# A change to a kernel

A Trainium2 kernel in Tile. Each change is traced through the code before it is run; then its result is given, and at the end why.

## The inputs

From the reference program:

~~~python
kernel_name = 'mk_seq_preln_d4_jaxref_r8_f404c4'
~~~

The reference program's inputs, by name, type and shape:

~~~text
L0_attn_x: float32 [8, 512, 128]
L0_attn_Wq: float32 [128, 128]
L0_attn_gq: float32 [128]
L0_attn_bq: float32 [128]
L0_attn_Wk: float32 [128, 128]
L0_attn_gk: float32 [128]
L0_attn_bk: float32 [128]
L0_attn_Wv: float32 [128, 128]
L0_attn_gv: float32 [128]
L0_attn_bv: float32 [128]
L0_attn_Wp: float32 [128, 128]
L0_attn_bp: float32 [128]
L0_ffn_Wm: float32 [128, 128]
L0_ffn_bm: float32 [128]
L0_ffn_expert_emb: float32 [16, 16]
L0_ffn_W1: float32 [16, 16, 64]
L0_ffn_b1: float32 [16, 64]
L0_ffn_W2: float32 [16, 64, 16]
L0_ffn_b2: float32 [16, 16]
L0_ffn_Wo: float32 [128, 128]
L0_ffn_bo: float32 [128]
L1_attn_w_qkv: float32 [384, 128]
L1_attn_w_out: float32 [128, 128]
L1_ffn_index_b: int32 [256]
L1_ffn_index_t: int32 [256]
L1_ffn_sw1: float32 [64, 128]
L1_ffn_sb1: float32 [64]
L1_ffn_sw2: float32 [64, 128]
L1_ffn_sb2: float32 [64]
L1_ffn_sw3: float32 [128, 64]
L1_ffn_sb3: float32 [128]
L1_ffn_s_ln_g: float32 [64]
L1_ffn_s_ln_b: float32 [64]
L1_ffn_sg_w: float32 [1, 128]
L1_ffn_sg_b: float32 [1]
L1_ffn_eg_w: float32 [8, 128]
L1_ffn_eg_b: float32 [8]
L1_ffn_exp_bias: float32 [8]
L1_ffn_ew1: float32 [8, 64, 128]
L1_ffn_eb1: float32 [8, 64]
L1_ffn_ew2: float32 [8, 64, 128]
L1_ffn_eb2: float32 [8, 64]
L1_ffn_ew3: float32 [8, 128, 64]
L1_ffn_eb3: float32 [8, 128]
L1_ffn_sel_ln_g: float32 [64]
L1_ffn_sel_ln_b: float32 [64]
L2_attn_q_w: float32 [16, 64, 128]
L2_attn_q_b: float32 [16, 1, 64]
L2_attn_k_w: float32 [16, 64, 128]
L2_attn_k_b: float32 [16, 1, 64]
L2_attn_v_w: float32 [16, 64, 128]
L2_attn_v_b: float32 [16, 1, 64]
L2_attn_l_w: float32 [128, 1024]
L2_attn_l_b: float32 [1, 128]
L2_ffn_expert_weights: float32 [1024, 2]
L2_ffn_expert_indices: int32 [1024, 2]
L2_ffn_w1_A: float32 [512, 128]
L2_ffn_w1_B: float32 [512, 512]
L2_ffn_w2_A: float32 [512, 512]
L2_ffn_w2_B: float32 [512, 128]
L3_attn_W1: float32 [128, 128]
L3_attn_W2: float32 [128, 128]
L3_attn_bias: float32 [128]
L3_attn_embeddings_table: float32 [21, 128]
L3_ffn_w_gate: float32 [352, 128]
L3_ffn_w_up: float32 [352, 128]
L3_ffn_w_down: float32 [128, 352]
~~~

## The kernel

This version passes the check below. Parts that the changes do not touch are left out, as marked.

~~~python
from types import SimpleNamespace
from contextlib import ExitStack, contextmanager
import numpy as np
import concourse.bacc as bacc
import concourse.bass as bass
import concourse.tile as tile
from concourse import mybir
from concourse.bass_utils import run_bass_kernel_spmd
F32 = mybir.dt.float32
I32 = mybir.dt.int32
U32 = mybir.dt.uint32
# ... lines 12 to 17 stand in the diff
TB = 512
J = TB // P
NT = NB * J
EPS = 1e-5
def _constants():
    p = np.arange(P)
    ident = np.eye(P)
    mask8 = p[:, None] // 8 == p[None, :] // 8
    mask16 = p[:, None] // 16 == p[None, :] // 16
    parts = {
        "ident": ident,
        "mask8": mask8,
        "mask16": mask16,
        "half16": (p[:, None] // 16) % 2 == np.arange(2)[None, :],
        "half64": p[:, None] // 64 == np.arange(2)[None, :],
# ... lines 33 to 41 left out
def _layout(w):
    parts = _constants()
    late = ("ident", "iota8", "iota512")
    blobs = {"c": {k: parts.pop(k) for k in late}, "ce": parts}
    blobs["a0"] = {
        "wq": w["L0_attn_Wq"].T,
        "wk": w["L0_attn_Wk"].T,
        "wv": w["L0_attn_Wv"].T,
        "wp": w["L0_attn_Wp"].T,
# ... lines 51 to 53 left out
    blobs["f0"] = {
# ... lines 55 to 60 left out
        "b2": np.tile(w["L0_ffn_b2"].T, (8, 1)),
# ... lines 62 to 77 left out
    blobs["a2"] = {
# ... lines 79 to 81 left out
        "qb": w["L2_attn_q_b"].reshape(8, P).T,
        "kb": w["L2_attn_k_b"].reshape(8, P).T,
# ... lines 84 to 97 left out
    blobs["l3w"] = {
# ... lines 99 to 101 left out
        "down": w["L3_ffn_w_down"],
# ... lines 103 to 108 left out
    blobs["bc"] = {
# ... lines 110 to 113 left out
        "vb": w["L2_attn_v_b"].reshape(1, 1024),
        "lb": w["L2_attn_l_b"].reshape(1, D),
        "bp": w["L0_attn_bp"][None, :],
        "bo": w["L0_ffn_bo"][None, :],
# ... lines 118 to 120 left out
def _joined(blobs):
    arrays, spans = {}, {}
    for blob, parts in blobs.items():
        at, spans[blob] = 0, {}
# ... lines 125 to 127 left out
        arrays[blob] = np.ascontiguousarray(np.concatenate(list(parts.values()), 1))
    return arrays, spans
def body(ctx, tc, dram, spans, x_in, ib, it, ic, ei, out):
    nc = tc.nc
    const = ctx.enter_context(tc.tile_pool(name="const", bufs=1))
    resid = ctx.enter_context(tc.tile_pool(name="resid", bufs=1))
    stat = ctx.enter_context(tc.tile_pool(name="stat", bufs=3))
    norm = ctx.enter_context(tc.tile_pool(name="norm", bufs=2))
    banks = {}
    @contextmanager
    def psum(tags):
        with tc.tile_pool(
            name="psum", bufs=1, space=bass.MemoryType.PSUM, reuse_waits="tile"
# ... lines 141 to 143 left out
    def bank2():
        return banks["pool"].tile([P, 2, TB], F32, tag="two", name="ps2", bufs=banks["tags"]["two"])
    def bank3():
        return banks["pool"].tile([P, 3, TB], F32, tag="three", name="ps3", bufs=banks["tags"]["three"])
    def bank(tag="one"):
        if tag == "one" and "own" in banks:
            return banks["own"]
        return banks["pool"].tile([P, TB], F32, tag=tag, name="ps1", bufs=banks["tags"][tag])
    early = ExitStack()
    first = early.enter_context(tc.tile_pool(name="first", bufs=1))
    def load(blob, engine, pool=const):
        rows, cols = dram[blob].shape
# ... lines 156 to 158 left out
    x = [resid.tile([P, J, D], F32, tag=f"x{b}", name=f"x{b}") for b in range(NB)]
    c = load("c", nc.scalar)
    c.update(load("ce", nc.scalar, first))
    for b in range(NB):
        nc.sync.dma_start(x[b], x_in[b * TB : (b + 1) * TB, :].rearrange("(j p) d -> p j d", p=P))
    a0 = load("a0", nc.scalar, first)
    rows = load("rows", nc.scalar, first)
    n_bc = dram["bc"].shape[1]
    bc_t = const.tile([P, n_bc], F32, tag="blob_bc", name="blob_bc")
    nc.sync.dma_start(bc_t, dram["bc"].partition_broadcast(P))
    bc = {k: bc_t[:, lo:hi] for k, (lo, hi) in spans["bc"].items()}
    f0 = load("f0", nc.scalar, first)
    l1 = load("l1", nc.sync, first)
    idx_bc = first.tile([P, 2, 256], I32, tag="idx_bc", name="idx_bc")
    idx_col = first.tile([P, 2, 2], I32, tag="idx_col", name="idx_col")
    for k, src in enumerate((ib, it)):
        nc.sync.dma_start(idx_bc[:, k, :], src.partition_broadcast(P))
# ... lines 176 to 179 left out
    f2, a2 = {}, {}
# ... lines 181 to 183 left out
    half = const.tile([P, 64], F32, tag="half", name="half")
    nc.vector.memset(half, -0.5)
    turn = [0]
    def evacuate(dst, src):
        turn[0] ^= 1
        if turn[0]:
            nc.scalar.copy(dst, src)
        else:
            nc.vector.tensor_copy(dst, src)
    def rstd_(t, var):
        nc.gpsimd.tensor_scalar(t, var, EPS, None, ALU.add)
        nc.gpsimd.tensor_tensor(t, t, half[:, : t.shape[-1]], ALU.pow)
    def mm(out_, lhs, rhs, start=True, stop=True):
        nc.tensor.matmul(out_, lhs, rhs, start=start, stop=stop)
    def by_token(terms, bias, width=D, tiles=J, by=None):
        ps = bank()
        pv = ps[:, : tiles * width].rearrange("p (j n) -> p j n", j=tiles)
        n = len(terms)
        for j in range(tiles):
            for i, (lhs, rhs) in enumerate(terms):
                last = bias is None and j == tiles - 1 and i == n - 1
                mm(pv[:, j, :], lhs(j), rhs, start=(j == 0 and i == 0), stop=last)
        if bias is not None:
            n = bias.shape[0]
            mm(
                pv,
                ones if by is None else by,
                bias.unsqueeze(1).to_broadcast([n, tiles, width]),
# ... lines 212 to 214 left out
        return pv
    def add_to_residual(b, pv):
        nc.vector.tensor_tensor(x[b], x[b], pv, ALU.add)
    def cols(t, j):
        return t[:, j * P : (j + 1) * P]
    def layer0():
        with ExitStack() as st:
            once = st.enter_context(tc.tile_pool(name="f0c", bufs=1))
# ... lines 223 to 226 left out
            h = once.tile([P, NB, TB], F32, tag="h", name="h")
            acc = once.tile([P, NB, TB], F32, tag="acc", name="acc")
            depth = once.tile([P, NB, TB], F32, tag="depth", name="depth")
            gates = [tc.dram_tile([P, TB], F32, name=f"gates{b}") for b in range(NB)]
            G = J * 8
            wide = [P, G, 16]
# ... lines 233 to 265 left out
            def stats(b):
                l0[b]["by"] = stats_of(x[b], J)
            def scale(b):
# ... lines 269 to 283 left out
            def project(b):
                for k, name in enumerate(("wv", "wq", "wk")):
                    ps = bank()
                    mm(ps, a0[name], l0[b]["xt"])
                    nc.scalar.copy(hs[k][:, b, :], ps)
                    nc.vector.bn_stats(bst[k][:, b, :], ps)
# ... lines 290 to 346 left out
            def choice(b):
                d, ex = by_expert(depth, b), by_expert(acc, b)
                place, top, sm = small("place"), small("top"), small("sm")
                eq, one, left = big("eq"), big("one"), big("left")
# ... lines 351 to 389 left out
            with (
                tc.tile_pool(name="a0h", bufs=1) as hp,
                tc.tile_pool(name="a0", bufs=2) as ap,
# ... lines 393 to 438 left out
            wp = st.enter_context(tc.tile_pool(name="f0", bufs=2))
            def spread(b, k):
                gs = wp.tile([P, 4, TB], F32, tag="gs", name="gs", bufs=3)
                src = gates[b].rearrange("(h k e) t -> k h e t", h=8, k=4)[k]
# ... lines 443 to 448 left out
            def first_half(b, e):
# ... lines 450 to 458 left out
                bias = f0["b1"][:, e : e + 1]
# ... lines 460 to 462 left out
            def second_half(b, e, hm, gs):
                po = bank()
# ... lines 465 to 525 left out
            with tc.manual_schedule():
# ... lines 527 to 550 left out
                def first(n):
# ... lines 552 to 600 left out
    def scaled(dst, src, by, n, j0=0):
        nb, rs = by
        for j in range(j0, n):
            nc.scalar.activation(
# ... lines 605 to 607 left out
                bias=nb[:, j : j + 1],
                scale=rs[:, j : j + 1],
            )
    t = [{} for _ in range(NB)]
    def stats(b):
        t[b]["by"] = stats_of(x[b], J)
    def scale(b, part=(0, J)):
# ... lines 615 to 617 left out
    def turned(pool, tag, src, bufs=2):
        ps = bank()
# ... lines 620 to 651 left out
        ps = bank()
# ... lines 653 to 657 left out
    def put_rows(b, pool, engine, tag=None):
        put = pool.tile([P, 4 if tag else 2, TB], F32, tag=tag or "put", name="put")
# ... lines 660 to 665 left out
        ps = bank()
# ... lines 667 to 676 left out
    def layer1():
        with tc.tile_pool(name="l1", bufs=2) as wp, tc.tile_pool(name="l1c", bufs=1) as once:
# ... lines 679 to 689 left out
            def project_q(b):
                pq = bank()
# ... lines 692 to 696 left out
            def project_kv(b):
                pk = bank2()
# ... lines 699 to 722 left out
            def attend(b):
                po = bank2()
# ... lines 725 to 732 left out
                pv = po[:, :, :288].rearrange("p a (j n) -> p a j n", j=2)
# ... lines 734 to 750 left out
            def output(b):
                ot = t[b]["ot"]
                add_to_residual(b, by_token([(lambda j: cols(ot, j), l1["wout"])], None))
# ... lines 754 to 764 left out
            def gated(z, pv, n):
                s = wp.tile([P, J, 64], F32, tag="s", name="s")
                nc.scalar.activation(s[:, :n, :], pv[:, :, :64], AF.Tanh, scale=0.5)
                def rest_of_it():
                    nc.vector.scalar_tensor_tensor(
                        s[:, :n, :], s[:, :n, :], 1.0, pv[:, :, :64], ALU.add, ALU.mult
                    )
                    nc.vector.scalar_tensor_tensor(
                        z, s[:, :n, :], 0.5, pv[:, :, 64:], ALU.mult, ALU.mult
                    )
                return rest_of_it
            def f_product(b):
                fxt = t[b]["fxt"]
                pv = by_token([(lambda j: cols(fxt, j), l1["sw12"])], bc["sb12"], by=top_row)
# ... lines 779 to 796 left out
            def z_turned(zn, i, n, by_vector=False):
# ... lines 798 to 806 left out
                nc.scalar.activation(
# ... lines 808 to 810 left out
                    bias=l1["slb"][:64],
                    scale=l1["slg"][:64],
# ... lines 813 to 815 left out
            def z_out(b):
                zt = zts[b % 2]
                pv = by_token([(lambda j: cols(zt, j), l1["sw3"][:65])], None)
                scaled_add(b, pv, rest)
            def z_out_by_three(b):
                zt = zts[b % 2]
                pv = by_token([(lambda j: cols(zt, j), l1["sw3"][:65])], None)
# ... lines 823 to 837 left out
                    c_["row", m] = row = once.tile([P, D], F32, tag=f"row{m}", name="row")
# ... lines 839 to 841 left out
            def chosen_products():
# ... lines 843 to 845 left out
                    nc.tensor.transpose(cols(ps, m), c_["row", m], ident)
# ... lines 847 to 859 left out
                for m in range(2):
                    two = c_["two"][m]
# ... lines 862 to 869 left out
            def chosen_gates():
                sc = c_["sc"]
                wide = [P, 2, 8]
                biased = once.tile(wide, F32, tag="biased", name="biased")
                c_["one"] = one = once.tile(wide, F32, tag="one", name="one")
# ... lines 875 to 878 left out
                bias = bc["exp_bias"].unsqueeze(1).to_broadcast(wide)
# ... lines 880 to 882 left out
                    at = wp.tile([P, 8], U32, tag="at", name="at")
# ... lines 884 to 896 left out
            def chosen_select():
                for m in range(2):
                    two, s = c_["two"][m], c_["s", m]
# ... lines 900 to 902 left out
                    one = c_["one"][:, m, :].unsqueeze(2).to_broadcast([P, 8, 64])
# ... lines 904 to 936 left out
            def chosen_spread():
                zn = c_["zn"]
                for m in range(2):
                    c_["ze", m] = ze = wp.tile([P, 8, 64], F32, tag="ze", name="ze")
                    nc.vector.tensor_tensor(
                        ze,
                        zn[:, m, :].unsqueeze(1).to_broadcast([P, 8, 64]),
                        c_["pick"][:, m, :].unsqueeze(2).to_broadcast([P, 8, 64]),
                        ALU.mult,
                    )
            def chosen_turn():
                z_turned(c_["zn"][:, 2:, :], 2, 2)
                pts = c_["pts"] = []
                for m in range(2):
                    pt = bank()
# ... lines 952 to 954 left out
                    zte = wp.tile([P, TB], F32, tag="zte", name="zte")
                    (nc.vector.tensor_copy if m else nc.scalar.copy)(zte, pt)
                    pts.append(zte)
            def chosen_shared_out():
                pv = by_token([(lambda j: cols(zts[2], j), l1["sw3"][:65])], None, tiles=2)
                for m in range(2):
                    nc.vector.tensor_scalar(
                        val[:, m, :], pv[:, m, :], c_["mix"][:, 0, m : m + 1], None, ALU.mult
                    )
            def chosen_products_out():
                pts = c_["pts"]
                c_["po"] = po = bank()
                for m in range(2):
                    pom = po[:, m * D : (m + 1) * D]
# ... lines 969 to 983 left out
            def chosen_out():
                po = c_["po"][:, : 2 * D].rearrange("p (m d) -> p m d", m=2)
                nc.vector.tensor_tensor(val, val, po, ALU.add)
# ... lines 987 to 991 left out
            def chosen_put_product():
                c_["pv"] = put_product(c_["put"])
            def chosen_put():
                scaled_add(0, c_["pv"], inv)
            stages = (
                (f_stats, -3),
                (turn_, 0),
                (lambda b: scale(b, (0, 3 if b > 2 else J)), 1),
# ... lines 1000 to 1002 left out
                (stats, 2),
# ... lines 1004 to 1008 left out
                (output, -2),
                (k_map, 0),
                (lambda b: b > 2 and scale(b, (3, J)), 1),
# ... lines 1012 to 1017 left out
            with tc.manual_schedule():
                nc.scalar.activation(
                    stat.tile([P, J], F32, tag="nb", name="nb")[:, :1], half[:, :1], AF.Exp
# ... lines 1021 to 1032 left out
                for b in range(1, NB):
# ... lines 1034 to 1036 left out
                for i in range(NB):
                    for f, lag in stages:
                        if 0 <= i + lag < NB and (f, i) != (turn_, 0):
# ... lines 1040 to 1042 left out
                output(6)
# ... lines 1044 to 1050 left out
                output(7)
# ... lines 1052 to 1057 left out
                c_["put"] = put_rows(0, wp, nc.vector)
# ... lines 1059 to 1082 left out
                t[5]["gated"]()
# ... lines 1084 to 1088 left out
                t[6]["gated"]()
# ... lines 1090 to 1093 left out
                t[7]["gated"]()
# ... lines 1095 to 1117 left out
                nc.gpsimd.tensor_tensor(
                    x[0], x[0], bc["lb"].unsqueeze(1).to_broadcast([P, J, D]), ALU.add
# ... lines 1120 to 1123 left out
    def fp4_scale(pool, src, blocks, bufs=1, room=None):
        shape = [P, blocks, 16]
        room = room or blocks
        s3 = src.rearrange("p (n k) -> p n k", k=16)
        sc = pool.tile([P, room], F32, tag=f"fsc{room}", name="fsc", bufs=bufs)[:, :blocks]
        rc = pool.tile([P, room], F32, tag=f"frc{room}", name="frc", bufs=bufs)[:, :blocks]
        a = pool.tile([P, room, 16], F32, tag=f"fa{room}", name="fa", bufs=bufs)[:, :blocks, :]
# ... lines 1131 to 1135 left out
        nc.vector.tensor_tensor(a, s3, rc.unsqueeze(2).to_broadcast(shape), ALU.mult)
        return sc, a
    def fp4_round(pool, dst, sc, a, blocks, room=None):
# ... lines 1139 to 1141 left out
        nc.vector.tensor_scalar(
            m.bitcast(I32), a.bitcast(I32), 0x7F800000, None, ALU.bitwise_and
        )
        nc.vector.tensor_scalar(m, m, 1.0, 1.5 * 2.0**22, ALU.max, ALU.mult)
        nc.vector.tensor_tensor(a, a, m, ALU.add)
        nc.vector.tensor_tensor(a, a, m, ALU.subtract)
        nc.gpsimd.tensor_tensor(
            dst.rearrange("p (n k) -> p n k", k=16),
            a,
            sc.unsqueeze(2).to_broadcast(shape),
            ALU.mult,
        )
    wt = {}
    gates2 = tc.dram_tile([8, 2, TB], F32, name="gates2")
    def late():
# ... lines 1157 to 1163 stand in the diff
            def hook(frame, kind):
                for f in steps.pop((frame, kind), ()):
                    f()
            def norm_steps(b, dst, bias=None, part=(0, J)):
                t = {}
                tiles = range(*part)
                js = slice(*part)
                def stats():
                    s6 = stat.tile([P, J, 6], F32, tag="s6", name="s6")
                    t["mv"] = mv = stat.tile([P, J, 2], F32, tag="mv", name="mv")
                    t["rs"] = rs = stat.tile([P, J], F32, tag="rs", name="rs")
                    for j in tiles:
                        nc.vector.bn_stats(s6[:, j, :], x[b][:, j, :])
                    for j in tiles:
# ... lines 1178 to 1182 left out
                def scale():
                    rs, nb = t["rs"], t["nb"]
                    t["xn"] = xn = norm.tile([P, J, D], F32, tag="xn", name="xn")
                    for j in tiles:
                        nc.scalar.activation(
                            xn[:, j, :],
                            x[b][:, j, :],
                            AF.Identity,
                            bias=nb[:, j : j + 1],
                            scale=rs[:, j : j + 1],
                        )
                    if bias is not None:
                        nc.gpsimd.tensor_tensor(
                            x[b][:, js, :],
                            x[b][:, js, :],
                            bc[bias].unsqueeze(1).to_broadcast([P, len(tiles), D]),
                            ALU.add,
                        )
                def turn_():
                    ps = bank()
# ... lines 1203 to 1205 left out
                return stats, scale, turn_, t
            def new_xt(b):
                def make():
                    xts[b] = wp.tile([P, TB], F32, tag="xt", name="xt")
                    return xts[b]
                return make
            def values(n):
                if n < N:
                    b, cc = divmod(n, 8)
                    ps = bank("c")
                    pv = ps.rearrange("p (j n) -> p j n", j=J)
                    for j in range(J):
                        mm(
                            pv[:, j, :],
                            cols(xts[b], j),
                            cols(a2["v"], cc),
# ... lines 1222 to 1242 stand in the diff
                    sm = wp.tile([P, J, 2], F32, tag="sm", name="sm")
                    vs = wp.tile([P, J, 2, 64], F32, tag="vs", name="vs")
                    exs[n] = ex, sm, vs
                ex, sm, vs = exs[n]
                tiles = (2 * half, 2 * half + 1)
                made = {}
                for kt in tiles:
                    ps = bank2()
                    for i in range(2):
                        r = slice(64 * i, 64 * (i + 1))
                        for m in range(2):
                            at_ = kt * P + 64 * m
                            mm(ps[64 * m : 64 * (m + 1), i, :], k[r, at_ : at_ + 64], q[r, :])
                    nm = wp.tile([P, 2], F32, tag="nm", name="nm", bufs=4)
                    nc.vector.tensor_reduce(nm, ps, AX.X, ALU.max, negate=True)
                    made[kt] = ps, nm
                for kt in tiles:
                    ps, nm = made[kt]
                    ex[kt] = wp.tile([P, 2, TB], F32, tag="ex", name="ex", bufs=7)
                    for i in range(2):
                        nc.scalar.activation(
                            ex[kt][:, i, :],
                            ps[:, i, :],
                            AF.Exp,
                            bias=nm[:, i : i + 1],
                            accum_out=sm[:, kt, i : i + 1],
                        )
                    if kt == tiles[0]:
                        between()
            def weigh(n, half):
                ex, sm, vs = exs[n]
                tiles = slice(2 * half, 2 * half + 2)
                nc.vector.reciprocal(sm[:, tiles, :], sm[:, tiles, :])
                nc.gpsimd.tensor_tensor(
                    vs[:, tiles, :, :],
                    vs_[n][:, tiles, :].rearrange("p j (i n) -> p j i n", i=2),
                    sm[:, tiles, :].unsqueeze(3).to_broadcast([P, 2, 2, 64]),
                    ALU.mult,
                )
            def context(n):
                ex, sm, vs = exs.pop(n)
                ps = bank("c")
# ... lines 1285 to 1293 left out
                ct = wp.tile([P, TB], F32, tag="ct", name="ct")
                nc.scalar.copy(ct, ps)
                return ct
            def output(n, ct):
                b, cc = divmod(n, 8)
                if cc == 0:
                    outs[b] = bank("o")
                for j in range(J):
                    mm(
                        cols(outs[b], j),
                        cols(ct, j),
                        cols(a2["l"], cc),
                        start=(cc == 0 and j == 0),
                        stop=(cc == 7 and j == J - 1),
                    )
                if cc == 7 and n < N - 1:
                    add_to_residual(b, outs[b].rearrange("p (j d) -> p j d", j=J))
# ... lines 1311 to 1313 left out
            def fetch(b):
                ges[b] = lp.tile([P, 4, TB], F32, tag="ge", name="ge")
                for i in range(2):
                    nc.sync.dma_start(
                        ges[b][64 * i : 64 * (i + 1), :, :],
                        gates2.rearrange("(c i) b t -> i b c t", i=2)[i, b]
                        .unsqueeze(0)
                        .to_broadcast([64, 4, TB]),
                    )
            def experts(b, xt, meanwhile):
                cg = lp.tile([P, 4, TB], F32, tag="cg", name="cg")
                hms, pcs = {}, {}
                def low(cc):
                    pa = bank()
                    mm(pa, cols(f2["w1a"], cc), xt)
                    a = lp.tile([P, TB], F32, tag="lowa", name="lowa", bufs=2)
                    nc.vector.tensor_copy(a, pa)
                    return a
                def up(cc, a, fs):
                    for f in fs:
                        hms[cc, f] = wp.tile([P, 2, TB], F32, tag="ex", name="hm", bufs=7)
                        p1 = bank2()
                        for i in range(2):
                            r = slice(64 * i, 64 * (i + 1))
                            mm(p1[:, i, :], w1b[r, cc, f * P : (f + 1) * P], a[r, :])
                        nc.scalar.activation(hms[cc, f], p1, AF.Gelu)
                def down(cc, fs):
                    if fs[0] == 0:
                        pcs[cc] = bank("c")
                    for f in fs:
                        for i in range(2):
                            e = 2 * cc + i
                            mm(
                                pcs[cc][64 * i : 64 * (i + 1), :],
                                w2a[:, f, e * 64 : (e + 1) * 64],
                                hms[cc, f][:, i, :],
# ... lines 1350 to 1352 left out
                    if fs[-1] == 3:
                        nc.vector.tensor_tensor(cg[:, cc, :], pcs[cc], ges[b][:, cc, :], ALU.mult)
                a = low(0)
                for cc in range(5):
                    nxt = low(cc + 1) if cc < 3 else None
                    for fs in ((0, 1), (2, 3)):
                        if cc < 4:
                            up(cc, a, fs)
                        if cc == 0 and fs[0] == 0:
                            meanwhile()
                        if cc > 0:
                            down(cc - 1, fs)
# ... lines 1365 to 1367 left out
                def last():
                    ps = bank("c")
# ... lines 1370 to 1378 left out
                    add_to_residual(b, ps.rearrange("p (j d) -> p j d", j=J))
                return last
# ... lines 1381 to 1383 left out
            def tap_weights():
                w = lp.tile([P, 4, TB], F32, tag="cg", name="tapw")
                more = lp.tile([P, TB], F32, tag="tapx", name="tapx")
                for k, i in enumerate(turned_taps):
                    part = w[:, k // 4, :] if k < 16 else more
                    tap_w[i] = cols(part, k % 4)
                    yield lambda i=i: nc.scalar.activation(
                        tap_w[i], l3["w2"], AF.Copy, scale=l3["taps"][:, i : i + 1]
                    )
            def shared3(b):
                t = {}
                def xp():
                    if "xp" not in t:
                        t["xp"] = lp.tile([P, pad + TB], F32, tag="xp", name="xp", bufs=2)
# ... lines 1398 to 1404 left out
            def layer3(b, xp, tile_, part=(0, J), conv_bank="one", h_tag="h"):
# ... lines 1406 to 1411 left out
                def block(tag, bufs=1):
                    return lambda: lp.tile([P, TB], F32, tag=tag, name=tag, bufs=bufs)
                def tap(i):
                    return xp()[:, pad - i + lo : pad - i + hi], l3["taps"][:, i : i + 1]
                def conv_v(*taps):
                    acc = tile_("acc", block("acc", 2))[:, lo:hi]
                    for i in taps:
                        src, w = tap(i)
                        if "acc" in t:
                            nc.vector.scalar_tensor_tensor(acc, src, w, acc, ALU.mult, ALU.add)
                        else:
                            nc.vector.tensor_scalar(acc, src, w, None, ALU.mult)
                        t["acc"] = acc
                def conv_s(*taps):
                    for i in taps:
                        src, w = tap(i)
                        if "acs" not in t:
                            t["acs"] = p = tile_("acs", block("acs", 2))[:, lo:hi]
                            nc.scalar.activation(p, src, AF.Copy, scale=w)
                        else:
                            p = block("prod", 3)()[:, :n]
                            nc.scalar.activation(p, src, AF.Copy, scale=w)
                            nc.gpsimd.tensor_tensor(t["acs"], t["acs"], p, ALU.add)
                def conv_p():
                    t["conv"] = ps = bank(conv_bank)
# ... lines 1437 to 1444 left out
                def conv_tile(j):
                    if j == j0:
                        t["conv"] = bank(conv_bank)
# ... lines 1448 to 1466 left out
                def conv_out():
# ... lines 1468 to 1478 left out
                def quant_x1():
                    src = t2["xn"][:, j0:j1, :].rearrange("p j d -> p (j d)")
                    t["fx"] = fp4_scale(lp, src, n // 16, 1 if whole else 2)
                def quant_x2():
                    t["xq"] = t["fx"][1].rearrange("p n k -> p (n k)")
                    fp4_round(lp, t["xq"], *t["fx"], n // 16)
                def turn_x():
                    ps = bank()
                    for j in range(j1 - j0):
                        nc.tensor.transpose(cols(ps, j), cols(t["xq"], j), ident)
                    t["xt"] = xt = tile_("xt", block("xt3", 2))[:, lo:hi]
                    nc.scalar.copy(xt, ps[:, :n])
                def h_tile():
                    if h_tag == "h":
                        return lp.tile([P, J, I3], F32, tag="h", name="h")
                    wide = lp.tile([P, 4, TB], F32, tag=h_tag, name="h")
                    flat = wide.rearrange("p a t -> p (a t)")
                    return flat[:, : J * I3].rearrange("p (j i) -> p j i", j=J)
                def gated(j, at_end=False, thirds=True):
                    h = tile_("h", h_tile)
                    if not at_end:
                        pg, pu = bank(), bank()
                    else:
                        two = bank2()
                        pg, pu = two[:, 0, :], two[:, 1, :]
                    mm(pg[:, :I3], cols(t["xt"], j - j0), wt["gate"])
                    mm(pu[:, :I3], cols(t["xt"], j - j0), wt["up"])
                    s = lp.tile([P, I3], F32, tag="s", name="s", bufs=2)
                    nc.scalar.activation(s, pg[:, :I3], AF.Tanh, scale=0.5)
                    if at_end and thirds:
                        u = block("prod", 3)()[:, :I3]
                        nc.scalar.activation(u, pu[:, :I3], AF.Copy, scale=0.5)
                    def rest():
                        nc.vector.scalar_tensor_tensor(s, s, 1.0, pg[:, :I3], ALU.add, ALU.mult)
                        if at_end and thirds:
                            nc.gpsimd.tensor_tensor(h[:, j, :], s, u, ALU.mult)
                        else:
                            nc.vector.scalar_tensor_tensor(
                                h[:, j, :], s, 0.5, pu[:, :I3], ALU.mult, ALU.mult
                            )
                    t["rest", j] = rest
                def gated_v(j):
                    t.pop(("rest", j))()
# ... lines 1522 to 1524 left out
                def quant_h1(i):
                    t["fh", i] = fp4_scale(lp, pair(i), 44)
                def quant_h2(i):
                    fp4_round(lp, pair(i), *t["fh", i], 44)
                def quant_h2_tile(i, j):
                    sc, a = t["fh", i]
                    k = slice(22 * j, 22 * (j + 1))
                    h = tile_("h", h_tile)
                    fp4_round(lp, h[:, 2 * i + j, :], sc[:, k], a[:, k, :], 22)
                def turn_h(i):
                    h = tile_("h", h_tile)
                    ht = tile_("ht", lambda: lp.tile([P, J, 3, P], F32, tag="ht", name="ht"))
                    for j in (2 * i, 2 * i + 1):
                        pt = bank()
                        for k, w in chunks:
                            nc.tensor.transpose(
                                pt[:w, k * P : (k + 1) * P], h[:, j, k * P : k * P + w], ident
                            )
                        nc.scalar.copy(
                            ht[:, j, :2, :], pt[:, : 2 * P].rearrange("p (i n) -> p i n", i=2)
                        )
                        nc.scalar.copy(ht[:96, j, 2, :], pt[:96, 2 * P : 3 * P])
                def down():
                    ht = tile_("ht", None)
                    po = bank()
                    for j in range(j0, j1):
                        for k, w in chunks:
                            mm(
                                cols(po, j),
                                ht[:w, j, k, :],
                                wt["down"][:w, k, :],
                                start=(j == j0 and k == 0),
                                stop=(j == j1 - 1 and k == 2),
                            )
                    added(po)
                    nc.sync.dma_start(
                        out[b * TB + lo : b * TB + hi, :].rearrange("(j p) d -> p j d", p=P),
                        x[b][:, j0:j1, :],
                    )
                stats, scale, turn_, _ = norm_steps(
                    b, lambda: xp()[:, pad + lo : pad + hi], "b3", part
# ... lines 1566 to 1619 stand in the diff
            start = [8 * b + (9 if b < 2 else 8) for b in range(NB)]
            experts_after = {}
            for b in range(2):
                made = {}
                def make(made=made):
                    made["xt"] = lp.tile([P, TB], F32, tag="xt3", name="xt3", bufs=2)
                    return made["xt"]
                stats, scale, turn_, _ = norm_steps(b, make)
                at(8 * b + 9, "V", stats)
                at(8 * b + 9, "G", scale)
                at(8 * b + 9, "E", turn_)
                experts_after[8 * b + 9] = (b, made)
            for b in range(NB - 1):
                last = planned(b, start[b])
            weights = []
            at(24, "G", lambda: weights.extend(tap_weights()))
            for k in range(len(turned_taps)):
                at(25 + k, "G", lambda: weights.pop(0)())
            def end():
                xp, tile_ = shared3(NB - 1)
                A, B = (
# ... lines 1641 to 1649 stand in the diff
                    h.added(outs[NB - 1])
                    h.stats()
                L.gated(0, True, False)
                L.gated(1, True, False)
                A.scale()
                A.turn_()
                L.gated_v(0)
                B.scale()
                L.gated(2, True, False)
                L.gated_v(1)
                B.turn_()
                L.gated(3, True, False)
                A.conv_tile(0)
                A.conv_tile(1)
                L.quant_h1(0)
                L.gated_v(2)
                L.quant_h2(0)
                L.gated_v(3)
                L.quant_h1(1)
                A.conv_added()
                A.stats2()
                L.turn_h(0)
                L.quant_h2(1)
                B.conv_tile(2)
                B.conv_tile(3)
                A.scale2()
                A.quant_x1()
                A.quant_x2()
                B.conv_added()
                B.stats2()
                A.turn_x()
                A.gated(0, True)
                B.scale2()
                A.gated(1, True)
                L.turn_h(1)
                A.gated_v(0)
                B.quant_x1()
                A.gated_v(1)
                B.quant_x2()
                L.down()
                keep_clock(6)
                B.turn_x()
                B.gated(2, True)
                B.gated(3, True)
                A.quant_h1(0)
                A.quant_h2(0)
                B.gated_v(2)
                B.gated_v(3)
                keep_clock(8)
                B.quant_h1(1)
                A.turn_h(0)
                B.quant_h2_tile(1, 0)
                B.quant_h2_tile(1, 1)
                A.down()
                keep_clock(22)
                B.turn_h(1)
                B.down()
            def weights_in_frames():
                raw, wq, g_ = {}, {}, {}
                def load_raw():
                    wide = lp.tile([P, 4, TB], F32, tag="cg", name="l3w")
                    flat = wide.rearrange("p a t -> p (a t)")[:, : dram["l3w"].shape[1]]
# ... lines 1712 to 1714 left out
                    for k, name in enumerate(("gate", "up", "down")):
                        wq[name] = q[:, 3 * D * k : 3 * D * (k + 1)]
                def rounded(name):
                    n = I3 if name == "down" else 3 * D
# ... lines 1719 to 1721 left out
                def turned_w(name):
                    ps = bank()
                    w_ = wq[name]
                    if name == "down":
# ... lines 1726 to 1729 left out
                        wt["down"] = const.tile([P, 3, P], F32, tag="wd", name="wd")
                        nc.vector.tensor_copy(
                            wt["down"][:, :2, :], ps[:, : 2 * P].rearrange("p (i n) -> p i n", i=2)
                        )
                        nc.vector.tensor_copy(wt["down"][:96, 2, :], ps[:96, 2 * P : 3 * P])
# ... lines 1735 to 1741 left out
                def gates_by_token():
                    s_ = lp.tile([P, I3], F32, tag="s", name="gk", bufs=2)
# ... lines 1744 to 1747 left out
                    nc.vector.tensor_tensor(
                        g3,
                        c["iota8"].unsqueeze(1).to_broadcast(shape),
                        ef.unsqueeze(2).to_broadcast(shape),
                        ALU.is_equal,
                    )
                    nc.vector.tensor_tensor(
                        g3, g3, raw["ew"].unsqueeze(2).to_broadcast(shape), ALU.mult
# ... lines 1756 to 1761 left out
                def gates_out():
                    pg = bank()
# ... lines 1764 to 1771 left out
                for frame, name in ((1, "gate"), (2, "up"), (4, "down")):
                    at(frame, "V", lambda name=name: rounded(name))
                    at(frame + 1, "E", lambda name=name: turned_w(name))
                at(5, "V", gates_by_token)
                at(6, "E", gates_out)
                at(7, "G", lambda: fetch(0))
            def rows_in(b):
                made = {}
                def fetch_rows():
                    made["rows"] = lp.tile([P, TB], F32, tag="acc", name="rows", bufs=2)
# ... lines 1782 to 1785 left out
                def add():
                    rows_ = made["rows"].rearrange("p (j d) -> p j d", j=J)
                    nc.gpsimd.tensor_tensor(x[b], x[b], rows_, ALU.add)
                return fetch_rows, add
            for b in range(1, NB):
                fetch_rows, add = rows_in(b)
                at(b - 1, "V", fetch_rows)
                at(b - 1, "E", add)
            weights_in_frames()
            with tc.manual_schedule():
                nc.vector.tensor_scalar(qb, a2["qb"], 0.125, None, ALU.mult)
                xts[0] = t[0]["next"]
                queries(0)
                for n in range(N):
                    scores(n, 0, lambda: (n > 0 or (values(0), queries(1)), hook(n, "P")))
                    if n - 1 in experts_after:
                        waiting()
                    hook(n, "V")
                    if n - 1 in exs:
# ... lines 1805 to 1816 stand in the diff
                        eb, made = experts_after[n]
                        kept = []
                        waiting = experts(eb, made["xt"], lambda: kept.append(context(n)))
                        ct = kept[0]
                end()
            assert not steps, steps
    with tc.manual_schedule():
        layer0()
        later = ctx.enter_context(tc.tile_pool(name="later", bufs=1, side="right"))
        f2.update(load("f2", nc.sync, later))
        a2.update(load("a2", nc.sync, later))
        with psum({"two": 2, "one": 4}):
            layer1()
        early.close()
        with psum({"two": 2, "c": 1, "o": 1, "one": 2}):
# ... lines 1832 to 1852 left out
def kernel(**inputs):
    nc, arrays = build(inputs)
    r = run_bass_kernel_spmd(nc, [arrays], core_ids=[0])
    return r.results[0]["out"].reshape(NB, TB, D)
~~~

## The check

Each version is built for the chip and then run in the instruction-level simulator with its race detector on. The run must end, and the outputs must be finite and agree with the reference within bounds. A version can fail by a data race, a semaphore race, a deadlock, NaN or inf, wrong values, a read of memory that it has not written, or a refusal by the build. The simulator fills memory that was never written with NaN and refuses most reads of bytes that still belong to an earlier tile. Tile gives a tile its slot at its first write; tiles of one tag take their slots in the order in which the code first writes them, while other ready work may be reordered; a deadlock over slots is found when the kernel is built.

## Change 1, to the kernel above

~~~diff
--- before.py
+++ after.py
@@ -12,6 +12,7 @@
 AF = mybir.ActivationFunctionType
 ALU = mybir.AluOpType
 AX = mybir.AxisListType
+SYNC = mybir.DependencyInfo(mybir.DependencyClass.Sync, mybir.DependencyReason.DATA)
 P = 128
 D = 128
 NB = 8
@@ -1157,7 +1158,7 @@
         with tc.tile_pool(name="a2", bufs=2) as wp, tc.tile_pool(name="l3", bufs=1) as lp:
             N = NB * 8
             qb = wp.tile([P, 8], F32, tag="qb", name="qb", bufs=1)
-            xts, vs_, qks, exs, outs = {}, {}, {}, {}, {}
+            xts, vs_, qks, exs, outs, cts = {}, {}, {}, {}, {}, {}
             steps = {}
             def at(frame, hook, *fs):
                 steps.setdefault((frame, hook), []).extend(fs)
@@ -1222,21 +1223,85 @@
                             start=(j == 0),
                             stop=(j == J - 1),
                         )
-                    vs_[n] = v = wp.tile([P, J, P], F32, tag="v", name="v")
-                    bias = cols(bc["vb"], cc).unsqueeze(1).to_broadcast([P, J, P])
-                    nc.vector.tensor_tensor(v, pv, bias, ALU.add)
+                    values_out(n, pv)
+            def values_out(n, pv):
+                vs_[n] = v = wp.tile([P, J, P], F32, tag="v", name="v")
+                bias = cols(bc["vb"], n % 8).unsqueeze(1).to_broadcast([P, J, P])
+                nc.vector.tensor_tensor(v, pv, bias, ALU.add)
             def queries(n):
                 if n < N:
                     b, cc = divmod(n, 8)
                     pk, pq = bank(), bank()
                     mm(pk, cols(a2["k"], cc), xts[b])
                     mm(pq, cols(a2["q"], cc), xts[b])
-                    q = wp.tile([P, TB], F32, tag="q", name="q", bufs=3)
-                    k = wp.tile([P, TB], F32, tag="k", name="k", bufs=3)
-                    nc.scalar.activation(q, pq, AF.Identity, bias=qb[:, cc : cc + 1], scale=0.125)
-                    nc.vector.tensor_scalar(k, pk, a2["kb"][:, cc : cc + 1], None, ALU.add)
-                    qks[n] = q, k
-            def scores(n, half, between):
+                    queries_out(n, pk, pq)
+            def queries_out(n, pk, pq):
+                cc = n % 8
+                q = wp.tile([P, TB], F32, tag="q", name="q", bufs=3)
+                k = wp.tile([P, TB], F32, tag="k", name="k", bufs=3)
+                nc.scalar.activation(q, pq, AF.Identity, bias=qb[:, cc : cc + 1], scale=0.125)
+                nc.vector.tensor_scalar(k, pk, a2["kb"][:, cc : cc + 1], None, ALU.add)
+                qks[n] = q, k
+            def project(n):
+                b, cc = divmod(n + 1, 8)
+                b2, cc2 = divmod(n + 2, 8)
+                bo, co = divmod(n - 1, 8)
+                pk, pq, pv = bank(), bank(), bank("c")
+                pv = pv.rearrange("p (j n) -> p j n", j=J)
+                if co == 0:
+                    outs[bo] = bank("o")
+                po = outs[bo].rearrange("p (j d) -> p j d", j=J)
+                ct, xq, xv = cts.pop(n - 1), xts[b2], xts[b]
+                ends, after = [], []
+                def put(*args, **kw):
+                    ins = nc.tensor.matmul(*args, **kw).ins
+                    ends[-1] = ins
+                    if after:
+                        tc.add_manual_dep(ins, after.pop().name, SYNC)
+                def slot(k):
+                    if k > 1:
+                        after.append(ends[k - 2])
+                    ends.append(None)
+                def wide(ps, w, r, first):
+                    for m in range(2):
+                        at_ = cc2 * P + 64 * m
+                        put(
+                            ps[64 * m : 64 * (m + 1), :],
+                            a2[w][r, at_ : at_ + 64],
+                            xq[r, :],
+                            start=first,
+                            stop=not first,
+                        )
+                def by_tokens(ps, src, w, r, start, stop):
+                    for j in range(J):
+                        for m in range(2):
+                            at_ = j * P + 64 * m
+                            put(
+                                ps[64 * m : 64 * (m + 1), j, :],
+                                src[r, at_ : at_ + 64],
+                                w[r, :],
+                                start=start and j == 0,
+                                stop=stop and j == J - 1,
+                            )
+                low, high = slice(0, 64), slice(64, P)
+                wl, wv = cols(a2["l"], co), cols(a2["v"], cc)
+                slot(0)
+                wide(pk, "k", low, True)
+                by_tokens(po, ct, wl, high, co == 0, False)
+                slot(1)
+                wide(pq, "q", low, True)
+                by_tokens(pv, xv, wv, high, True, False)
+                slot(2)
+                wide(pk, "k", high, False)
+                by_tokens(po, ct, wl, low, False, co == 7)
+                slot(3)
+                wide(pq, "q", high, False)
+                by_tokens(pv, xv, wv, low, False, True)
+                queries_out(n + 2, pk, pq)
+                if co == 7:
+                    add_to_residual(bo, po)
+                values_out(n + 1, pv)
+            def scores(n, half, between=lambda: None):
                 q, k = qks[n]
                 if half == 0:
                     ex = {}
@@ -1566,54 +1631,62 @@
                 )
                 stats2, scale2, _, t2 = norm_steps(b, None, None, part)
                 return SimpleNamespace(**{k: v for k, v in locals().items() if callable(v)})
-            early_q = set()
             def planned(b, f0_):
                 s = layer3(b, *shared3(b))
-                soon = b < 2 or b == NB - 2
-                z = 9 - soon
+                soon = b < 2
+                last_one = b == NB - 2
+                w = int(b == NB - 3)
+                z = 10 - soon
                 plan = [
-                    (1, "V", s.stats) if b < 2 else (0, "E", s.stats),
+                    (1, "V", s.stats) if soon else (0, "E", s.stats),
                     (1, "G", s.scale),
                     (1, "E", s.turn_),
-                    (2, "V", lambda: s.conv_v(1, 2, 3, 4)),
+                    (2, "V", lambda: s.conv_v(1, 2, 3)),
                     (2, "G", lambda: s.conv_s(6, 7)),
                     (2, "E", lambda: s.conv_s(8, 9, 10)),
-                    (2, "E", lambda: s.conv_v(5)),
+                    (3, "V", lambda: s.conv_v(4, 5)),
                     (3, "G", lambda: s.conv_s(11, 12)),
                     (3, "E", lambda: s.conv_s(13, 14, 15)),
                     (4, "G", lambda: s.conv_s(16, 17)),
                     (4, "E", lambda: s.conv_s(18, 19, 20)),
                     (5, "V", s.join),
-                    (5, "E", s.conv_out),
-                    (5, "E", s.stats2),
-                    (6, "G", s.scale2),
-                    (6, "E", s.quant_x1) if soon else (7, "V", s.quant_x1),
-                    (z - 1, "V", s.quant_x2),
-                    (z - 1, "E", s.turn_x),
                 ]
-                for j in range(J):
-                    if b > 0 and j > 0:
-                        early_q.add(f0_ + z + j)
-                        plan.append((z + j, "E", lambda j=j: s.gated(j)))
-                        plan.append((z + j + 1, "V", lambda j=j: s.gated_v(j)))
-                    else:
+                if last_one:
+                    plan += [
+                        (5, "E", s.conv_out),
+                        (5, "E", s.stats2),
+                        (6, "G", s.scale2),
+                        (6, "E", s.quant_x1),
+                        (7, "V", s.quant_x2),
+                        (7, "E", s.turn_x),
+                    ]
+                else:
+                    plan += [
+                        (6, "P", s.conv_out),
+                        (6, "V", s.stats2),
+                        (6, "E", s.scale2),
+                        (7, "V", s.quant_x1),
+                        (7, "E", s.quant_x2) if soon else (8, "V", s.quant_x2),
+                        (z - 1, "P", s.turn_x),
+                    ]
+                    for j in range(J):
                         plan.append((z + j, "P", lambda j=j: s.gated(j)))
                         plan.append((z + j, "V", lambda j=j: s.gated_v(j)))
-                plan += [
-                    (z + 2, "V", lambda: s.quant_h1(0)),
-                    (z + 3, "V", lambda: s.quant_h2(0)),
-                    (z + 4, "V", lambda: s.quant_h1(1)),
-                    (z + 5, "V", lambda: s.quant_h2(1)),
-                    (z + 5, "P", lambda: s.turn_h(0)),
-                    (z + 6, "P", lambda: s.turn_h(1)),
-                    (z + 6, "E", s.down),
-                ]
+                    plan += [
+                        (z + 2, "V", lambda: s.quant_h1(0)),
+                        (z + 3, "V", lambda: s.quant_h2(0)),
+                        (z + 4, "V", lambda: s.quant_h1(1)),
+                        (z + 5 - w, *"VE"[w], lambda: s.quant_h2(1)),
+                        (z + 5 - w, "P", lambda: s.turn_h(0)),
+                        (z + 6 - w, "P", lambda: s.turn_h(1)),
+                        (z + 7 - 2 * w, "E", s.down),
+                    ]
                 for frame, kind, f in plan:
                     at(f0_ + frame, kind, f)
                 return s
             for b in range(1, NB):
                 stats, scale, turn_, _ = norm_steps(b, new_xt(b), "lb")
-                n = max(8 * b - 10, 3)
+                n = max(8 * b - 8, 3)
                 at(n, "V", stats)
                 at(n + 1, "G", scale)
                 at(n + 1, "E", turn_)
@@ -1641,9 +1714,6 @@
                     layer3(NB - 1, xp, tile_, (2 * i, 2 * i + 2), "co"[i], "ge") for i in range(2)
                 )
                 L = last
-                f = start[NB - 2]
-                for key in [k for k in steps if k[0] >= f + 8]:
-                    del steps[key]
                 ct = context(N - 1)
                 output(N - 1, ct)
                 for h in (A, B):
@@ -1805,12 +1875,15 @@
                         ct = context(n - 1)
                     weigh(n, 0)
                     hook(n, "G")
-                    scores(n, 1, lambda: queries(n + 2) if n in early_q else None)
-                    if n not in early_q:
+                    scores(n, 1)
+                    if 0 < n < N - 2:
+                        cts[n - 1] = ct
+                        project(n)
+                    else:
                         queries(n + 2)
-                    if n > 0:
-                        output(n - 1, ct)
-                    values(n + 1)
+                        if n > 0:
+                            output(n - 1, ct)
+                        values(n + 1)
                     weigh(n, 1)
                     hook(n, "E")
                     if n in experts_after:
~~~

### Trace

1. The diff, hunk by hunk.
- Hunk 1: adds `SYNC`, a Sync dependency.
- Hunk 2: adds the dict `cts`.
- Hunk 3: splits off `values_out` and `queries_out`. Adds `project(n)`, which writes `pk`, `pq` (tag "one"), `pv` (tag "c") and `po` (tag "o") with K=64, M=64 matmuls in four slots with manual edges. `between` gets a default.
- Hunk 4: removes `early_q`, moves layer-3 steps to other frames, shortens the plan of b=6, and moves the `xts[b]` norm from `8*b-10` to `8*b-8`.
- Hunk 5: removes the `del steps[key]` loop in `end()`.
- Hunk 6: frames 1..61 call `project(n)`; frames 0, 62 and 63 keep the old calls.

2. Names in `project`. With TB=512, P=128, NB=8: J=4, N=64. `xts[b2]` is first needed when n+2=8b, at frame 8b-2. It is made at hook (n+1,"E"): for b=1, n=max(0,3)=3 gives frame 4, before 6. For b≥2 it is frame 8b-7, before 8b-2. Tag "xt" has 2 slots: for b≥3, `xts[b]` at frame 8b-7 reuses the slot of `xts[b-2]`, last read for values of n+1=8b-9, at frame 8b-10. `cts[n-1]` is set just before its pop. `outs[0]` is made at n=1 (co=0); `outs[7]` at n=57. Frames 62 and 63 call `output(61)`, `output(62)` with cc=5, 6, start false, and `end()` closes with `output(63)`. All names exist in time.

3. Matmul operands. `wide`: lhsT `a2[w][r, at_:at_+64]` is [64,64], rhs `xq[r,:]` is [64,512] from the same start partition, out is 64 partitions × 512 fp32, one bank. `by_tokens`: lhsT [64,64], rhs `w[r,:]` [64,128], out [64,128]. Starts are 0 or 64. The low and high halves together cover the contraction over 128 partitions, as `cols(a2["k"], cc)` against `xts[b]` did.

4. Accumulation flags. The Trainium skill page "PSUM — Partial Sum Buffer" states that a first matmul clears the written-bits of the whole bank on the quadrants it writes, and a later matmul adds where set and overwrites where clear. Does a second start wipe an open sum?
- `pk` slot 0: m=0 clears quadrants 0-1, m=1 clears quadrants 2-3; disjoint. Slot 2 adds.
- `pv` slot 1: j=0, m=0 and m=1 start in disjoint quadrants; j=1..3 find clear bits and overwrite columns 128..511. Slot 3 adds to all.
- `po`: start only at co==0, j==0, for both m; the low pass and co=1..7 add. Stop falls at co==7, j==3, once per m.
No sum is lost.

5. Row tiles in one bank. The same page states that different row tiles may not write one bank at once without software ordering, whereas different column tiles may. Pairs inside `project`:
- `pk`: slot 0 low, slot 2 high. `po`: slot 0 high, slot 2 low.
- `pq`: slot 1 low, slot 3 high. `pv`: slot 1 high, slot 3 low.
`slot(2)` appends `ends[0]`, the last matmul of slot 0, then appends None, so `ends[-1]` is index 2. The first `put` of slot 2 takes the edge through `tc.add_manual_dep(ins, after.pop().name, SYNC)`. `slot(3)` does the same with `ends[1]`. The Trainium skill page "TensorE: Matmul & The Clock Gate" states that matmuls start and end in program order, so completion of `ends[0]` covers all of slot 0, and later matmuls of slot 2 start after its first. Adjacent slots: slot 0 writes pk and po, slot 1 pq and pv, slot 2 pk and po, so neighbours never share a bank. These four pairs are ordered, given that `tc.manual_schedule()` keeps the written order; its definition is not printed.

6. `po` across frames. `outs[bo]` stays live for eight frames. Slot 2 of frame n writes it from the low rows; slot 0 of frame n+1 writes it from the high rows. `ends` is local to the call and `slot(0)` adds no edge. Does another dependency order them? The first matmul of slot 0 writes `pk`, a new "one" tile in a pool of 2 slots with `reuse_waits="tile"`. In a frame with no other `bank()` call it takes the slot of the previous `pk`, read by `tensor_scalar(k, pk, ...)`, which follows only the pk part of slot 2, ahead of the po part. That chain alone falls short. The po matmul of slot 0 also reads `ct`, written by `nc.scalar.copy(ct, ps)` from a "c" tile. Tag "c" has one slot, held before by `pv` of frame n, whose reader `tensor_tensor(v, pv, bias, ALU.add)` waits for slot 3 of frame n. Slot 3 ends after slot 2. The chain po-low → slot 3 → v add → context matmuls → ct copy → po-high is made of completion waits, and closes the gap.

7. Experts frames 9 and 17. `ct=context(9)` comes from `meanwhile()` after `project(9)`, so its "c" tile follows `pv` of frame 9 and the same chain holds. `exs.pop(9)` skips the context in frame 10, and `cts[9]` is `kept[0]`. At frame 62 the full-array `output(61, ct)` reads a `ct` ordered the same way.

8. Slots. `pv` is first written in slot 1, after context's tile is freed by the `ct` copy. `pk`, `pq` need both "one" slots. Steps `gated(j)` at "P" hold `pg`, `pu`, released by `gated_v(j)` at "V" of the same frame, before `project`. The removed "E"/"V" variant that spanned frames is gone with `early_q`. Tag "q"/"k" has 3 slots for n, n+1, n+2; unchanged. `outs[bo]` at co==0 follows the `add_to_residual` of the frame before. No cycle appears.

9. Layer-3 timing. `add_to_residual(bo)` still falls in frame 8b+8, before "E"; stats at (0,"E") of start 8b+8 follows it. Tag "h" and "ht" have one slot. For b=2 to 4, z=10: gated at frames 10..13, `quant_h1(0)` at 12, `quant_h1(1)` at 14, `quant_h2(1)` at 15 "V", `turn_h(1)` at 16 "P", `down` at 17 "E". The next block's `gated(0)` is at 8+10=18, after both. b=1 (start 17, z=9): down at 33; b=2 gated at 34. b=0: gated 18..21, down 25; b=1 gated 26.

10. b=5, start 48, w=1: `quant_h1(1)` 62 "V", `quant_h2(1)` 62 "E", `turn_h(0)` 62 "P" after `quant_h2(0)` at 61, `turn_h(1)` 63 "P", `down` 63 "E". b=6, start 56: last steps at 63. All keys are ≤63, so `assert not steps` holds without the deleted loop.

11. The one-slot scale tiles: x uses `fa32`, h uses `fa44`; distinct tags. `quant_x1` at 7 and `quant_x2` at 7 "E" or 8 "V" precede `turn_x` at "P" of z-1 (8 or 9). Tag "xn" has 2 slots; among its users are the layer-3 scale at relative 1, the `xts` scale at frame 8b-7 and the experts' scale at frames 9 and 17 (each turned that frame), and `scale2` at 6, read by 7; never more than two are live. Tag "xt3": read until relative 13, rewritten two blocks later. For b=5 `conv_out` at 54 and b=6 at 61 do not overlap. The bodies of `join` and `conv_out` are left out; `join` at 5 "V" follows `conv_v(4,5)` at 3 and the last `conv_s` at 4.

12. Weighing. No fault follows from the printed lines. The riskiest new access is the high-row write of `po` in slot 0, against the low-row write of the frame before; the read of `ct` through the single "c" slot orders it. Inside a frame, the `add_manual_dep` line orders the pairs. The remaining risk is a bank-conflict report on these row tiles, or a slot cycle in omitted lines. The forecast is a pass.

Verdict before the run: it passes the check (chance of passing: 66 in 100).

### Result

The version failed with a data race.

~~~text
PsumBankConflict: PSUM bank conflict (core 0): PE WRITE(ps1_5453) and the earlier PE WRITE(ps1_5453) both use PSUM bank 0, partitions 0-31, and nothing orders them: the earlier instruction is PE instruction #1828 and engine PE is only synchronized with PE instructions through #1819. PSUM collision: two Tensor Engine matmuls from different row tiles (stationary operands at SBUF partitions 0 and 64, tiling mode 64x64) write the same PSUM bank quadrant (partitions 0-63 and 0-63) without ordering. The PE array runs different row tiles of one tiling mode concurrently; on trn2 this is NRT error 1004 (PSUM_COLLISION) at 4 or more fp32 columns per matmul and silently wrong sums at 1-2 columns.
Prior Instruction I-5457 :  PE Matmult out=[dt.float32@ps1_5453_set:[[512, 64], [1, 512]]] in=[dt.float32@xt_5262_set:[[512, 64], [1, 512]], dt.float32@blob_a2_3808_set+1408:[[4112, 64], [1, 64]]] start_tensor_calc=True stop_tensor_calc=False tile_size=(64, 64) tile_position=(0, 0) 
Current Instruction I-5477 :  PE Matmult out=[dt.float32@ps1_5453_set:[[512, 64], [1, 512]]] in=[dt.float32@xt_5262_set+32768:[[512, 64], [1, 512]], dt.float32@blob_a2_3808_set+264576:[[4112, 64], [1, 64]]] start_tensor_calc=False stop_tensor_calc=True tile_size=(64, 64) tile_position=(64, 0) 
~~~

## Trying a fix

The message sets prior write I-5457, SBUF partition 0, against current write I-5477, partition 64: one PSUM bank, partitions 0-63, mode 64x64. Both read `xt` and write `ps1_5453`, 20 matmuls apart: two `wide` plus eight `by_tokens` in each of slots 0 and 1. They are the first `pk` writes of `slot(0)` and `slot(2)`. I-5477 is where `tc.add_manual_dep(ins, after.pop().name, SYNC)` puts its edge, yet PE stands synchronized only through #1819, before #1828. The edge between two PE instructions thus likely produced no wait, and queue order does not part row tiles. Slot 3 relies on the same line. One repair is a completion wait through another engine: a VectorE read of `po` and `pv`, whose next write opens the later slot.

~~~diff
--- before.py
+++ after.py
@@ -13,5 +13,4 @@
 ALU = mybir.AluOpType
 AX = mybir.AxisListType
-SYNC = mybir.DependencyInfo(mybir.DependencyClass.Sync, mybir.DependencyReason.DATA)
 P = 128
 D = 128
@@ -1253,14 +1252,9 @@
                 po = outs[bo].rearrange("p (j d) -> p j d", j=J)
                 ct, xq, xv = cts.pop(n - 1), xts[b2], xts[b]
-                ends, after = [], []
                 def put(*args, **kw):
-                    ins = nc.tensor.matmul(*args, **kw).ins
-                    ends[-1] = ins
-                    if after:
-                        tc.add_manual_dep(ins, after.pop().name, SYNC)
-                def slot(k):
-                    if k > 1:
-                        after.append(ends[k - 2])
-                    ends.append(None)
+                    nc.tensor.matmul(*args, **kw)
+                def settle(ps):
+                    seen = wp.tile([P, J], F32, tag="nm", name="seen", bufs=4)
+                    nc.vector.tensor_copy(seen, ps[:, :, P - 1])
                 def wide(ps, w, r, first):
                     for m in range(2):
@@ -1286,16 +1280,14 @@
                 low, high = slice(0, 64), slice(64, P)
                 wl, wv = cols(a2["l"], co), cols(a2["v"], cc)
-                slot(0)
                 wide(pk, "k", low, True)
                 by_tokens(po, ct, wl, high, co == 0, False)
-                slot(1)
+                settle(po)
                 wide(pq, "q", low, True)
                 by_tokens(pv, xv, wv, high, True, False)
-                slot(2)
+                settle(pv)
+                by_tokens(po, ct, wl, low, False, co == 7)
                 wide(pk, "k", high, False)
-                by_tokens(po, ct, wl, low, False, co == 7)
-                slot(3)
+                by_tokens(pv, xv, wv, low, False, True)
                 wide(pq, "q", high, False)
-                by_tokens(pv, xv, wv, low, False, True)
                 queries_out(n + 2, pk, pq)
                 if co == 7:
~~~

Each `settle` reads one column per token block on all 128 partitions, so VectorE waits for the last matmul of its slot. The next `po` or `pv` write then waits for that read, and `pk` or `pq` follows it in the queue. Sums and start flags are unchanged. Tag "nm" has four slots, all short-lived; 16 bytes per partition fit the padding. Risks are a refused read inside an open accumulation and a later fault among the moved layer-3 steps; a pass is somewhat likelier. Chance of passing: 69 in 100.

The patched version stopped with an error in the simulator.

~~~text
RuntimeError: Attempt to read from psum tensor ps1_5456 but that data is in the middle of an accumulation group. 
~~~

### A second try, on top of the first

The first patch fell short: the race message is gone before it could be tested, because the simulator refuses the added read. `ps1_5456` is likely `outs[0]`: the tiles of `pk`, `pq`, `pv`, `po` take numbers 5453 to 5456, and I-5457 is the first matmul. At n=1 `by_tokens(po, ct, wl, high, co == 0, False)` starts a sum whose stop comes only at `co == 7`, yet `settle(po)` reads it at once; `settle(pv)` has the same slip, its stop coming only in the low pass. The completion wait can instead rest on a finished group in another bank. A small full-array matmul into a "two" tile closes each slot, VectorE reads it, and the next such matmul waits for that read before the later slot. Slots 0, 1 and 2 each need one.

~~~diff
--- before.py
+++ after.py
@@ -1254,7 +1254,9 @@
                 def put(*args, **kw):
                     nc.tensor.matmul(*args, **kw)
-                def settle(ps):
+                mark = bank2()
+                def settle():
+                    mm(mark[:, 0, :J], ident, ident[:, :J])
                     seen = wp.tile([P, J], F32, tag="nm", name="seen", bufs=4)
-                    nc.vector.tensor_copy(seen, ps[:, :, P - 1])
+                    nc.vector.tensor_copy(seen, mark[:, 0, :J])
                 def wide(ps, w, r, first):
                     for m in range(2):
@@ -1282,10 +1284,11 @@
                 wide(pk, "k", low, True)
                 by_tokens(po, ct, wl, high, co == 0, False)
-                settle(po)
+                settle()
                 wide(pq, "q", low, True)
                 by_tokens(pv, xv, wv, high, True, False)
-                settle(pv)
+                settle()
                 by_tokens(po, ct, wl, low, False, co == 7)
                 wide(pk, "k", high, False)
+                settle()
                 by_tokens(pv, xv, wv, low, False, True)
                 wide(pq, "q", high, False)
~~~

The second marker waits for the read of the first, which followed slot 0, so slot 2 starts after slot 0 has ended; the third marker does the same for slots 1 and 3. Each marker group starts and stops in one matmul, so its read is allowed. The "two" slot comes from scores whose readers stand earlier in every queue, so no slot cycle is expected. Three small "nm" tiles per frame fit four slots. The moved layer-3 steps remain the main risk. Chance of passing: 75 in 100.

The patched version passed the check.

The race report is gone, though the patched version was not run on a chip. The patch cures the missing order on all four pairs. It also adds order: `mark = bank2()` takes a "two" slot, so the first marker likely waits for readers of a `scores` tile, and the matmuls after that marker can no longer overlap those ScalarE reads. The swap of `pk` and `po`, of `pq` and `pv`, and the third read were not tested alone.

## Why change 1 failed

The rule comes from the Trainium skill page "PSUM — Partial Sum Buffer": two different row tiles of one tiling mode writing one bank quadrant need software synchronisation. Before the change `mm(pk, cols(a2["k"], cc), xts[b])` used all 128 rows in one matmul, and `scores` still gives each row half its own bank. That page reports error 1004 for such collisions on trn2; whether these two writes would overlap on a chip is not settled.

The trace in hindsight. Step 5 listed the right pairs and closed them wrongly: "These four pairs are ordered, given that `tc.manual_schedule()` keeps the written order". It never asked which engines the ends of the `SYNC` edge sit on. The printed `put` shows `nc.tensor.matmul` at both. In-order start and end, cited from the TensorE page, extends a completion wait over a slot but does not supply one; row tiles overlap in that order.

Step 12 repeated the error with "the `add_manual_dep` line orders the pairs" and ranked the cross-frame `po` write as riskiest. Step 6's chain there crosses VectorE and ScalarE, and the patched version drew no report on it. The frame numbers of steps 2, 9 and 10 recount correctly.

Step 11 is also inexact, without harm: it leaves out that the experts' `made["xt"]` tiles share the two slots of tag "xt3". The quant frames given there also leave out b=6, whose `quant_x1`, `quant_x2` and `turn_x` stand at relative 6 "E", 7 "V" and 7 "E", still in order. The moved layer-3 steps passed with the rest.

To carry over. When matmuls of different row tiles of one tiling mode write one quadrant of a PSUM bank, as the halves of a split contraction do here, check that a completion wait or an explicit drain separates them. A manual Sync edge between two TensorE matmuls gave none here, while a chain through another engine passed the check.
